# A change to a kernel

A Trainium2 kernel in raw Bass. Each change is traced through the code before it is run; then its result is given, and at the end why.

## The inputs

The reference program's inputs, by name, type and shape:

~~~text
x: float32 [32, 64, 128]
ctx_1024: float32 [32, 64, 128]
fside_Bx16xSxS2_0: float32 [32, 16, 64, 64]
L0_xattn_Wq1: float32 [16, 128, 8]
L0_xattn_Wk1: float32 [16, 128, 8]
L0_xattn_Wv1: float32 [16, 128, 8]
L0_xattn_Wq2: float32 [16, 128, 8]
L0_xattn_Wk2: float32 [16, 128, 8]
L0_xattn_Wv2: float32 [16, 128, 8]
L0_xattn_ln1_g: float32 [128]
L0_xattn_ln1_b: float32 [128]
L0_xattn_ln2_g: float32 [128]
L0_xattn_ln2_b: float32 [128]
L0_xattn_ln3_g: float32 [128]
L0_xattn_ln3_b: float32 [128]
L0_xattn_fc1_w: float32 [128, 128]
L0_xattn_fc1_b: float32 [128]
L0_xattn_fc2_w: float32 [128, 128]
L0_xattn_fc2_b: float32 [128]
L1_xattn_wq: float32 [128, 1024]
L1_xattn_bq: float32 [1024]
L1_xattn_wk: float32 [128, 1024]
L1_xattn_bk: float32 [1024]
L1_xattn_wv: float32 [128, 1024]
L1_xattn_bv: float32 [1024]
L1_xattn_wo: float32 [1024, 128]
L1_xattn_bo: float32 [128]
L1_xattn_ln_g: float32 [128]
L1_xattn_ln_b: float32 [128]
~~~

## The kernel

This version passes the check below.

~~~python
from contextlib import ExitStack
import numpy as np
import concourse.bass as bass
from concourse import mybir
F32 = mybir.dt.float32
BF16 = mybir.dt.bfloat16
F32R = mybir.dt.float32r
ALU = mybir.AluOpType
ACT = mybir.ActivationFunctionType
AX = mybir.AxisListType
P = 128
B, S, D, H = 32, 64, 128, 16
PAIRS = B // 2
DK0 = D // H
DK1 = 64
HD = H * DK1
J = H // 2
HALF = H * S // 2
EPS0, EPS1 = 1e-5, 1e-6
BIG = -1e30
SLOT = 16
CONST = dict(ident=P, blockones=P, hmask=H, vmask=P, row1=1, power=1, eps0=1, eps1=1)
def constants():
    p = np.arange(P)
    c = {
        "ident": np.eye(P),
        "blockones": p[:, None] // S == p[None] // S,
        "hmask": p[:, None] // DK0 == np.arange(H)[None],
        "vmask": p[:, None] // S == (np.arange(P)[None] // DK0) % 2,
        "row1": p[:, None] % S + 1,
        "power": np.full((P, 1), -0.5),
        "eps0": np.full((P, 1), EPS0),
        "eps1": np.full((P, 1), EPS1),
    }
    return np.concatenate([c[k].astype(np.float32) for k in CONST], axis=1)
def bass_two_blocks(nc, consts, columns, x, xT, ctxn, ctxT, fs, Wq1, Wk1, Wv1, Wq2, Wk2, Wv2, fc1T, fc2T,
                    vecs, fc1b, wq, wk, wvT, wo, bq, bk, bv, out):
    with ExitStack() as stack:
        def sb(name, shape, dt=F32):
            return stack.enter_context(nc.sbuf_tensor(name, shape, dt))
        def ps(name):
            return stack.enter_context(nc.psum_tensor(name, [P, HALF], F32))
        def sem(name):
            return stack.enter_context(nc.semaphore(name))
        cst = sb("cst", [P, sum(CONST.values())])
        at, cut = {}, 0
        for k, w in CONST.items():
            at[k] = cst[:, cut:cut + w]
            cut += w
        ident = at["ident"]
        bones = sb("bones", [P, P], BF16)
        bigid = sb("bigid", [P, P], BF16)
        iota_f, iota = sb("iota_f", [P, S * H]), sb("iota", [P, S, H], BF16)
        W = {}
        for n in ("Wq1", "Wk1", "Wv1", "Wq2", "Wk2", "Wv2", "fc1T", "fc2T"):
            W[n] = sb(n + "_sb", [P, P])
        wq_sb, wk_sb = sb("wq_sb", [P, HD]), sb("wk_sb", [P, HD])
        wvT_sb, wo_sb = sb("wvT_sb", [P, J, D]), sb("wo_sb", [P, J, D])
        wvo_hi, wvo_lo = sb("wvo_hi", [P, 2, J, D], F32R), sb("wvo_lo", [P, 2, J, D], F32R)
        VEC = ("ln1_g", "ln1_b", "ln2_g", "ln2_b", "ln3_g", "ln3_b", "ln_g", "ln_b", "bo", "fc2_b")
        vec_sb = sb("vec_sb", [P, len(VEC), D])
        vec = {n: vec_sb[:, k, :] for k, n in enumerate(VEC)}
        fc1b_sb = sb("fc1b_sb", [P, 1])
        bq_sb, bk_sb, bv_sb = (sb(n, [P, J]) for n in ("bq_sb", "bk_sb", "bv_sb"))
        bq8 = sb("bq8", [P, J])
        obias = sb("obias", [P, D])
        w_self, w_columns, w_block0, w_block1, w_fold = (
            sem(n) for n in ("w_self", "w_columns", "w_block0", "w_block1", "w_fold"))
        ready, zeroed = sem("ready"), sem("zeroed")
        bvo_ready, wvo_ready, wvo_high, wvo_split = (
            sem(n) for n in ("bvo_ready", "wvo_ready", "wvo_high", "wvo_split"))
        class Chain:
            pass
        def attention(name):
            a = Chain()
            a.E, a.X = ps(name + "_E"), ps(name + "_X")
            a.qk = sb(name + "_qk", [P, 2, P])
            a.kblk = sb(name + "_kblk", [P, H, P])
            a.q0 = sb(name + "_q0", [P, 2, H])
            a.nz = sb(name + "_nz", [P, H], BF16)
            a.thr = sb(name + "_thr", [P, H], BF16)
            a.lenpos = sb(name + "_lenpos", [P, H])
            a.mask = sb(name + "_mask", [P, S, H], BF16)
            a.mx = sb(name + "_mx", [P, H])
            a.S = sb(name + "_S", [P, H * S])
            a.V = sb(name + "_V", [P, 2, H, SLOT])
            a.PT = sb(name + "_PT", [P, H * S])
            a.zT = sb(name + "_zT", [P, 2, P])
            a.den = sb(name + "_den", [P, H])
            a.rd = sb(name + "_rd", [P, H])
            a.zn = sb(name + "_zn", [P, D])
            a.s_qkv = sem(name + "_qkv")
            a.s_qk = sem(name + "_qk")
            a.s_q0 = sem(name + "_q0")
            a.s_v = sem(name + "_v")
            a.s_kblk = sem(name + "_kblk")
            a.s_e0 = sem(name + "_e0")
            a.s_nz = sem(name + "_nz")
            a.s_cnt = sem(name + "_cnt")
            a.s_thr = sem(name + "_thr")
            a.s_mask = sem(name + "_mask")
            a.s_e = sem(name + "_e")
            a.s_max = sem(name + "_max")
            a.s_sub = sem(name + "_sub")
            a.s_p = sem(name + "_p")
            a.s_pt = sem(name + "_pt")
            a.s_pts = sem(name + "_pts")
            a.s_zt = sem(name + "_zt")
            a.s_zts = sem(name + "_zts")
            a.s_z = sem(name + "_z")
            a.s_zn = sem(name + "_zn")
            return a
        def norm(name, g, b, eps, out_ap):
            l = Chain()
            l.y = sb(name + "_y", [P, D])
            l.st = sb(name + "_st", [P, 6])
            l.mv = sb(name + "_mv", [P, 2])
            l.ve = sb(name + "_ve", [P, 1])
            l.rstd = sb(name + "_rstd", [P, 1])
            l.xh = sb(name + "_xh", [P, D])
            l.xg = sb(name + "_xg", [P, D])
            l.g, l.b, l.eps, l.out = vec[g], vec[b], eps, out_ap
            l.s_y, l.s_st, l.s_rstd, l.s_xh, l.s_xg, l.s_out = (
                sem(name + "_" + s) for s in ("y", "st", "rstd", "xh", "xg", "out"))
            return l
        h1 = sb("h1", [P, D + 1])
        h2 = sb("h2", [P, D])
        x2 = sb("x2", [P, D])
        osb = sb("osb", [P, D])
        A, Bc = attention("A"), attention("B")
        L1 = norm("L1", "ln1_g", "ln1_b", "eps0", h1[:, 0:D])
        L2 = norm("L2", "ln2_g", "ln2_b", "eps0", x2[:])
        L3 = norm("L3", "ln3_g", "ln3_b", "eps0", h2[:])
        L4 = norm("L4", "ln_g", "ln_b", "eps1", osb[:])
        A.xT, A.xn, A.am = sb("A_xT", [P, P]), sb("A_xn", [P, D]), sb("A_am", [P, 1])
        s_xTl, s_xnl, s_m0 = sem("s_xTl"), sem("s_xnl"), sem("s_m0")
        x1r = sb("x1r", [P, D + 1])
        cn, cm, xc = sb("cn", [P, D]), sb("cm", [P, D]), sb("xc", [P, 2, P])
        am1, m1 = sb("am1", [P, 1]), sb("m1", [P, 1])
        x2T, hT, ffn = sb("x2T", [P, P]), sb("hT", [P, P]), sb("ffn", [P, D])
        s_cnl, s_h1c, s_cm, s_xt, s_xts = (sem(n) for n in ("s_cnl", "s_h1c", "s_cm", "s_xt", "s_xts"))
        s_f1, s_f1s, s_f2, s_f2s, s_f3, s_ffn = (sem(n) for n in ("s_f1", "s_f1s", "s_f2", "s_f2s", "s_f3", "s_ffn"))
        C = Chain()
        C.E, C.X = [ps("C_E0"), ps("C_E1")], [ps("C_X0"), ps("C_X1")]
        cT, f = sb("cT", [P, P]), sb("f", [P, H, S])
        kst, Kz = sb("kst", [P, J, P]), sb("Kz", [P, 2, J, P])
        cT_hi, cT_lo = sb("cT_hi", [P, P], F32R), sb("cT_lo", [P, P], F32R)
        vst, VW = sb("vst", [P, 2, J, D]), sb("VW", [P, 2, J, D])
        x3T, x3r, qT = sb("x3T", [P, P]), sb("x3r", [P, D]), sb("qT", [P, J, P])
        Sc, Pc = sb("Sc", [P, H * S]), sb("Pc", [P, H * S])
        mxc, denc, rdc = sb("mxc", [P, H]), sb("denc", [P, H]), sb("rdc", [P, H])
        PTc = sb("PTc", [P, H * S])
        C.s_cTl = sem("C_cTl")
        C.s_fl = sem("C_fl")
        C.s_k = sem("C_k")
        C.s_ks = sem("C_ks")
        C.s_kz = sem("C_kz")
        C.s_v = sem("C_v")
        C.s_vs = sem("C_vs")
        C.s_vz = sem("C_vz")
        C.s_chi = sem("C_chi")
        C.s_clo = sem("C_clo")
        C.s_x3t = sem("C_x3t")
        C.s_x3ts = sem("C_x3ts")
        C.s_x3r = sem("C_x3r")
        C.s_q = sem("C_q")
        C.s_qs = sem("C_qs")
        C.s_e = sem("C_e")
        C.s_s = sem("C_s")
        C.s_max = sem("C_max")
        C.s_sub = sem("C_sub")
        C.s_p = sem("C_p")
        C.s_den = sem("C_den")
        C.s_rd = sem("C_rd")
        C.s_nrm = sem("C_nrm")
        C.s_pt = sem("C_pt")
        C.s_pts = sem("C_pts")
        C.s_o = sem("C_o")
        s_st = sem("s_stored")
        passed, sp_passed = sem("passed"), sem("sp_passed")
        def first_pair(n):
            return isinstance(n, int) and n == 0
        def second_pair(n):
            return isinstance(n, int) and n == 1
        def reused(n):
            return not isinstance(n, int) or n > 0
        def heads(ap):
            return ap.rearrange("p (h t) -> p h t", t=S)
        def run(eng, steps, body_counts):
            first, last = body_counts
            def body(i):
                for chain, step, ahead in ORDER:
                    fn = steps.get(chain + "." + step)
                    n = i + ahead
                    if fn and not (isinstance(n, int) and not 0 <= n < PAIRS):
                        fn(n)
            for i in range(-AHEAD, first):
                body(i)
            with eng.Fori(first, last) as i:
                body(i)
            for i in range(last, PAIRS):
                body(i)
        ENG = (1, PAIRS - AHEAD)
        SPR = (1, PAIRS - AHEAD - 1)
        block = stack.enter_context(nc.Block())
        @block.sync
        def _(sp):
            def pair(ap, n):
                return ap[bass.ds(n * P, P), :]
            def load_x(n):
                if reused(n):
                    sp.wait_ge(A.s_qkv, n)
                sp.dma_start(A.xT[:], xT[:, bass.ds(n * P, P)]).then_inc(s_xTl, 16)
                if reused(n):
                    sp.wait_ge(L1.s_y, n)
                sp.dma_start(A.xn[:], pair(x, n)).then_inc(s_xnl, 16)
            def load_cn(n):
                if reused(n):
                    sp.wait_ge(s_cm, 3 * n)
                sp.dma_start(cn[:], pair(ctxn, n)).then_inc(s_cnl, 16)
            def load_c(n):
                if reused(n):
                    sp.wait_ge(C.s_v, 4 * n)
                    sp.sem_inc(sp_passed, 1)
                sp.dma_start(cT[:], ctxT[:, bass.ds(n * P, P)]).then_inc(C.s_cTl, 16)
            def load_f(n):
                if reused(n):
                    sp.wait_ge(C.s_s, 2 * n)
                sp.dma_start(f[:].rearrange("p h t -> p (h t)"), pair(fs, n)).then_inc(C.s_fl, 16)
            load_x(0)
            for n, ap in (("Wq1", Wq1), ("Wk1", Wk1), ("Wv1", Wv1)):
                sp.dma_start(W[n][:], ap).then_inc(w_self, 16)
            sp.dma_start(cst[:], consts).then_inc(w_self, 16)
            sp.dma_start(iota_f[:], columns.to_broadcast([P, S * H])).then_inc(w_columns, 16)
            for n, ap in (("Wq2", Wq2), ("Wk2", Wk2), ("Wv2", Wv2), ("fc1T", fc1T), ("fc2T", fc2T)):
                sp.dma_start(W[n][:], ap).then_inc(w_block0, 16)
            sp.dma_start(vec_sb[:], vecs.rearrange("(o v) d -> o v d", o=1).to_broadcast([P, len(VEC), D])
                         ).then_inc(w_block0, 16)
            sp.dma_start(fc1b_sb[:], fc1b).then_inc(w_block0, 16)
            load_cn(0)
            for t, ap in ((bq_sb, bq), (bk_sb, bk), (bv_sb, bv)):
                sp.dma_start(t[:], ap).then_inc(w_block0, 16)
            for t, ap in ((wvT_sb, wvT), (wo_sb, wo)):
                sp.dma_start(t[:], ap.rearrange("(j p) d -> p j d", p=P)).then_inc(w_fold, 16)
            for t, ap in ((wk_sb, wk), (wq_sb, wq)):
                sp.dma_start(t[:], ap).then_inc(w_block1, 16)
            load_c(0)
            load_f(0)
            def next_pair(load):
                def step(n):
                    if isinstance(n, int) and n + 1 >= PAIRS:
                        return
                    load(n + 1)
                return step
            def kz(n):
                sp.wait_ge(C.s_ks, 2 * n + 2)
                if reused(n):
                    sp.wait_ge(C.s_e, 2 * n)
                if first_pair(n):
                    sp.wait_ge(zeroed, 1)
                for hl in range(2):
                    r = slice(64 * hl, 64 * hl + 64)
                    sp.dma_start(Kz[r, hl], kst[r]).then_inc(C.s_kz, 16)
            def vz(n):
                if reused(n):
                    sp.wait_ge(C.s_o, 2 * n)
                sp.wait_ge(C.s_vs, 4 * n + 4)
                for hl in range(2):
                    for b in range(2):
                        sp.dma_start(VW[S * hl:S * hl + S, b], vst[S * b:S * b + S, hl]).then_inc(C.s_vz, 16)
            def store(n):
                sp.wait_ge(L4.s_out, n + 1)
                sp.dma_start(pair(out, n), osb[:]).then_inc(s_st, 16)
            run(sp, {"A.loadx": next_pair(load_x), "B.loadc": next_pair(load_cn), "C.loadc": next_pair(load_c),
                     "C.loadf": next_pair(load_f), "C.kz": kz, "C.vz": vz, "C.store": store}, SPR)
            sp.wait_ge(s_st, 16 * PAIRS)
        @block.tensor
        def _(pe):
            mm, tr = nc.tensor.matmul, nc.tensor.transpose
            def fold_weights():
                pe.wait_ge(w_fold, 16 * 2)
                for hl in range(2):
                    r = slice(DK1 * hl, DK1 * hl + DK1)
                    for j in range(J):
                        bank = (C.X, C.E)[hl][j // 4]
                        last = mm(bank[:, (j % 4) * P:(j % 4 + 1) * P], wvT_sb[r, j], wo_sb[r, j], start=True,
                                  stop=True)
                last.then_inc(wvo_ready, 1)
            def qkv(a, wqkv, xq, xkv):
                def step(n):
                    if a is A:
                        pe.wait_ge(s_xTl, 16 * n + 16)
                        if reused(n):
                            pe.wait_ge(A.s_zn, 3 * n)
                    else:
                        pe.wait_ge(s_xts, n + 1)
                        if first_pair(n):
                            pe.wait_ge(w_block0, 16 * 10)
                    mm(a.X[:, 0:P], wqkv[0][:], xq, start=True, stop=True)
                    mm(a.X[:, P:2 * P], wqkv[1][:], xkv, start=True, stop=True)
                    for b in range(2):
                        for r in range(2):
                            last = mm(a.X[S * r:S * r + S, (2 + b) * P:(3 + b) * P], xkv[:, S * b:S * b + S],
                                      wqkv[2][:], start=True, stop=True)
                    last.then_inc(a.s_qkv, 1)
                    if a is A and second_pair(n):
                        fold_weights()
                return step
            def e0(a):
                def step(n):
                    pe.wait_ge(a.s_q0, 2 * n + 2)
                    if reused(n):
                        pe.wait_ge(a.s_zts, n)
                    for b in range(2):
                        last = mm(a.E[S * b:S * b + S, 0:H], a.qk[:, 1, S * b:S * b + S], a.q0[:, b], start=True,
                                  stop=True)
                    last.then_inc(a.s_e0, 1)
                return step
            def cnt(a):
                def step(n):
                    pe.wait_ge(a.s_nz, n + 1)
                    mm(a.E[:, H:2 * H], bones[:], a.nz[:], start=True, stop=True).then_inc(a.s_cnt, 1)
                return step
            def energy(a, hf):
                def step(n):
                    pe.wait_ge(a.s_kblk, 2 * n + 1 + hf)
                    if hf == 0:
                        pe.wait_ge(a.s_thr, 2 * n + 2)
                    else:
                        pe.wait_ge(a.s_sub, 2 * n + 1)
                    for b in range(2):
                        mm(a.E[S * b:S * b + S, :], a.qk[:, 0, S * b:S * b + S],
                           a.kblk[:, 8 * hf:8 * hf + 8, S * b:S * b + S], start=True, stop=False,
                           skip_group_check=True)
                    pe.wait_ge(a.s_mask, n + 1)
                    mm(a.E[:, :], bigid[:], a.mask[:, :, 8 * hf:8 * hf + 8].rearrange("p t h -> p h t"),
                       start=False, stop=True, skip_group_check=True).then_inc(a.s_e, 1)
                return step
            def pt(a, hf):
                def step(n):
                    pe.wait_ge(a.s_p, 2 * n + 1 + hf)
                    if hf == 0:
                        pe.wait_ge(a.s_v, 2 * n + 2)
                    else:
                        pe.wait_ge(a.s_pts, 2 * n + 1)
                    for j in range(4):
                        last = tr(a.X[:, j * P:(j + 1) * P], a.S[:, (4 * hf + j) * P:(4 * hf + j + 1) * P], ident)
                    last.then_inc(a.s_pt, 1)
                return step
            def pv(a, hf):
                def step(n):
                    pe.wait_ge(a.s_pts, 2 * n + 1 + hf)
                    pe.wait_ge(a.s_sub, 2 * n + 2)
                    for j in range(4 * hf, 4 * hf + 4):
                        for b in range(2):
                            q = 32 * (j % 4)
                            c = (j // 4) * P + S * b
                            last = mm(a.E[q:q + 32, c:c + S], a.V[:, b, 2 * j:2 * j + 2].rearrange("p a c -> p (a c)"),
                                      a.PT[:, j * P + S * b:j * P + S * b + S], start=True, stop=True)
                    last.then_inc(a.s_zt, 1)
                return step
            def z(a):
                def step(n):
                    pe.wait_ge(a.s_zts, n + 1)
                    for c in range(2):
                        last = tr(a.X[:, c * P:(c + 1) * P], a.zT[:, c], ident)
                    last.then_inc(a.s_z, 1)
                return step
            def b_tr(n):
                pe.wait_ge(s_cm, 3 * n + 3)
                if reused(n):
                    pe.wait_ge(s_ffn, n)
                tr(Bc.X[:, 0:P], x1r[:, 0:D], ident)
                tr(Bc.X[:, P:2 * P], cm[:], ident).then_inc(s_xt, 1)
            def f1(n):
                pe.wait_ge(L2.s_out, n + 1)
                tr(Bc.X[:, 0:P], x2[:], ident).then_inc(s_f1, 1)
            def f2(n):
                pe.wait_ge(s_f1s, n + 1)
                mm(Bc.E[:, 0:P], W["fc1T"][:], x2T[:], start=True, stop=True).then_inc(s_f2, 1)
            def f3(n):
                pe.wait_ge(s_f2s, n + 1)
                mm(Bc.X[:, 0:P], hT[:], W["fc2T"][:], start=True, stop=True).then_inc(s_f3, 1)
            def c_k(g):
                def step(n):
                    if g == 0:
                        pe.wait_ge(C.s_cTl, 16 * n + 16)
                    if g == 0 and first_pair(n):
                        pe.wait_ge(w_block0, 16 * 10)
                        pe.wait_ge(wvo_split, 4)
                        for j in range(J):
                            last = mm(C.E[0][:, 0:D], bv_sb[:, j:j + 1].to_broadcast([P, P]), wo_sb[:, j],
                                      start=(j == 0), stop=(j == J - 1))
                        last.then_inc(bvo_ready, 1)
                        pe.wait_ge(w_block1, 16 * 2)
                    if reused(n):
                        pe.wait_ge(C.s_vs, 4 * n)
                    for j in range(4):
                        c = (4 * g + j) * P
                        last = mm(C.X[g][:, j * P:(j + 1) * P], wk_sb[:, c:c + P], cT[:], start=True, stop=True)
                    last.then_inc(C.s_k, 1)
                return step
            def c_v(m):
                hl, q = m // 2, m % 2
                def step(n):
                    pe.wait_ge(C.s_clo, n + 1)
                    if hl == 0:
                        pe.wait_ge(C.s_ks, 2 * n + 1 + q)
                    else:
                        pe.wait_ge(C.s_vs, 4 * n + 1 + q)
                    hi, lo = (w[:, hl, 4 * q:4 * q + 4].rearrange("p j d -> p (j d)") for w in (wvo_hi, wvo_lo))
                    mm(C.X[q][:, :], cT_hi[:], hi, start=True, stop=False)
                    mm(C.X[q][:, :], cT_hi[:], lo, start=False, stop=False)
                    mm(C.X[q][:, :], cT_lo[:], hi, start=False, stop=True).then_inc(C.s_v, 1)
                return step
            def c_x3t(n):
                pe.wait_ge(L3.s_out, n + 1)
                if reused(n):
                    pe.wait_ge(L4.s_y, n)
                if first_pair(n):
                    pe.wait_ge(bvo_ready, 2)
                tr(C.E[0][:, 0:P], h2[:], ident).then_inc(C.s_x3t, 1)
            def c_q(g):
                def step(n):
                    pe.wait_ge(C.s_x3ts, n + 1)
                    for j in range(4):
                        c = (4 * g + j) * P
                        last = mm(C.E[g][:, j * P:(j + 1) * P], wq_sb[:, c:c + P], x3T[:], start=True, stop=True)
                    last.then_inc(C.s_q, 1)
                return step
            def c_e(g):
                def step(n):
                    pe.wait_ge(C.s_qs, 2 * n + 1 + g)
                    if g == 0:
                        pe.wait_ge(C.s_kz, 32 * n + 32)
                    for j in range(4):
                        for b in range(2):
                            last = mm(C.E[g][S * b:S * b + S, j * P:(j + 1) * P], qT[:, 4 * g + j, S * b:S * b + S],
                                      Kz[:, :, 4 * g + j, S * b:S * b + S], start=True, stop=True)
                    last.then_inc(C.s_e, 1)
                return step
            def c_pt(g):
                def step(n):
                    pe.wait_ge(C.s_nrm, 2 * n + 1 + g)
                    for j in range(4):
                        c = (4 * g + j) * P
                        last = tr(C.E[g][:, j * P:(j + 1) * P], Pc[:, c:c + P], ident)
                    last.then_inc(C.s_pt, 1)
                return step
            def c_o(g):
                def step(n):
                    pe.wait_ge(C.s_pts, 2 * n + 1 + g)
                    if g == 0:
                        pe.wait_ge(C.s_vz, 64 * n + 64)
                    for j in range(4 * g, 4 * g + 4):
                        for b in range(2):
                            c = j * P + S * b
                            last = mm(C.E[0][S * b:S * b + S, 0:D], PTc[:, c:c + S], VW[:, b, j],
                                      start=(j == 0), stop=(j == J - 1), skip_group_check=True)
                    last.then_inc(C.s_o, 1)
                return step
            steps = {"B.tr": b_tr, "B.f1": f1, "B.f2": f2, "B.f3": f3, "C.x3t": c_x3t,
                     "A.qkv": qkv(A, [W[n] for n in ("Wq1", "Wk1", "Wv1")], A.xT[:], A.xT[:]),
                     "B.qkv": qkv(Bc, [W[n] for n in ("Wq2", "Wk2", "Wv2")], xc[:, 0], xc[:, 1])}
            for g in range(2):
                steps |= {f"C.k_{g}": c_k(g), f"C.v_{g}": c_v(g), f"C.v_{g + 2}": c_v(g + 2),
                          f"C.q_{g}": c_q(g), f"C.e_{g}": c_e(g), f"C.pt_{g}": c_pt(g), f"C.o_{g}": c_o(g)}
            for nm, a in (("A", A), ("B", Bc)):
                steps |= {nm + ".e0": e0(a), nm + ".cnt": cnt(a), nm + ".e_0": energy(a, 0), nm + ".e_1": energy(a, 1),
                          nm + ".pt_0": pt(a, 0), nm + ".pt_1": pt(a, 1),
                          nm + ".pv_0": pv(a, 0), nm + ".pv_1": pv(a, 1), nm + ".z": z(a)}
            pe.wait_ge(w_self, 16 * 4)
            run(pe, steps, ENG)
        @block.scalar
        def _(act):
            def copy_folded():
                act.wait_ge(wvo_ready, 1)
                for hl in range(2):
                    for q in range(2):
                        act.copy(wvo_hi[:, hl, 4 * q:4 * q + 4].rearrange("p j d -> p (j d)"),
                                 (C.X, C.E)[hl][q][:, :]).then_inc(wvo_high, 1)
            def qk(a):
                def step(n):
                    act.wait_ge(a.s_qkv, n + 1)
                    act.copy(a.qk[:].rearrange("p a c -> p (a c)"), a.X[:, 0:2 * P]).then_inc(a.s_qk, 1)
                    if a is A and second_pair(n):
                        copy_folded()
                return step
            def exp(a, hf):
                def step(n):
                    act.wait_ge(a.s_sub, 2 * n + 1 + hf)
                    v = a.S[:, hf * HALF:(hf + 1) * HALF]
                    act.activation(v, v, ACT.Exp, scale=float(DK0) ** -0.5).then_inc(a.s_p, 1)
                return step
            def pts(a, hf):
                def step(n):
                    act.wait_ge(a.s_pt, 2 * n + 1 + hf)
                    act.copy(a.PT[:, hf * HALF:(hf + 1) * HALF], a.X[:, :]).then_inc(a.s_pts, 1)
                return step
            def zts(a):
                def step(n):
                    act.wait_ge(a.s_zt, 2 * n + 2)
                    act.copy(a.zT[:].rearrange("p a c -> p (a c)"), a.E[:, 0:2 * P]).then_inc(a.s_zts, 1)
                return step
            def h1c(n):
                act.wait_ge(L1.s_out, n + 1)
                act.wait_ge(s_m0, 2 * n + 2)
                if reused(n):
                    act.wait_ge(L3.s_y, n)
                act.copy(x1r[:], h1[:]).then_inc(s_h1c, 1)
            def xts(n):
                act.wait_ge(s_xt, n + 1)
                act.copy(xc[:].rearrange("p a c -> p (a c)"), Bc.X[:, 0:2 * P]).then_inc(s_xts, 1)
            def f1s(n):
                act.wait_ge(s_f1, n + 1)
                act.copy(x2T[:], Bc.X[:, 0:P]).then_inc(s_f1s, 1)
            def f2s(n):
                act.wait_ge(s_f2, n + 1)
                if first_pair(n):
                    act.wait_ge(w_block0, 16 * 10)
                act.activation(hT[:], Bc.E[:, 0:P], ACT.Relu, bias=fc1b_sb[:, 0:1]).then_inc(s_f2s, 1)
            def chi(n):
                act.wait_ge(C.s_cTl, 16 * n + 16)
                if reused(n):
                    act.wait_ge(C.s_v, 4 * n)
                act.copy(cT_hi[:], cT[:]).then_inc(C.s_chi, 1)
            def vs(m):
                hl, q = m // 2, m % 2
                def step(n):
                    act.wait_ge(C.s_v, 4 * n + 1 + m)
                    if m == 0 and reused(n):
                        act.wait_ge(C.s_vz, 64 * n)
                    act.copy(vst[:, hl, 4 * q:4 * q + 4].rearrange("p j d -> p (j d)"), C.X[q][:, :]
                             ).then_inc(C.s_vs, 1)
                return step
            def x3ts(n):
                act.wait_ge(C.s_x3t, n + 1)
                act.copy(x3T[:], C.E[0][:, 0:P]).then_inc(C.s_x3ts, 1)
            def qs(g):
                def step(n):
                    act.wait_ge(C.s_q, 2 * n + 1 + g)
                    for j in range(4):
                        last = act.activation(qT[:, 4 * g + j], C.E[g][:, j * P:(j + 1) * P], ACT.Identity,
                                              bias=bq8[:, 4 * g + j:4 * g + j + 1], scale=float(DK1) ** -0.5)
                    last.then_inc(C.s_qs, 1)
                return step
            def c_exp(g):
                def step(n):
                    act.wait_ge(C.s_sub, 2 * n + 1 + g)
                    act.activation(Pc[:, g * HALF:(g + 1) * HALF], Sc[:, g * HALF:(g + 1) * HALF],
                                   ACT.Exp).then_inc(C.s_p, 1)
                return step
            def c_pts(g):
                def step(n):
                    act.wait_ge(C.s_pt, 2 * n + 1 + g)
                    act.copy(PTc[:, g * HALF:(g + 1) * HALF], C.E[g][:, :]).then_inc(C.s_pts, 1)
                return step
            steps = {"B.h1c": h1c, "B.xts": xts, "B.f1s": f1s, "B.f2s": f2s, "C.x3ts": x3ts, "C.chi": chi}
            for nm, a in (("A", A), ("B", Bc)):
                steps |= {nm + ".qk": qk(a), nm + ".exp_0": exp(a, 0), nm + ".exp_1": exp(a, 1),
                          nm + ".pts_0": pts(a, 0), nm + ".pts_1": pts(a, 1), nm + ".zts": zts(a)}
            for g in range(2):
                steps |= {f"C.vs_{g}": vs(g), f"C.vs_{g + 2}": vs(g + 2), f"C.qs_{g}": qs(g),
                          f"C.exp_{g}": c_exp(g), f"C.pts_{g}": c_pts(g)}
            run(act, steps, ENG)
        @block.vector
        def _(dve):
            tt, ts = dve.tensor_tensor, dve.tensor_scalar
            dve.memset(A.V[:], 0.0).then_inc(ready, 1)
            dve.memset(Bc.V[:], 0.0).then_inc(ready, 1)
            dve.wait_ge(w_self, 16 * 4)
            dve.wait_ge(ready, 2)
            for a in (A, Bc):
                dve.tensor_copy(a.V[:, :, :, DK0:DK0 + 1].rearrange("p b (j l) o -> p (b j) (l o)", l=2),
                                at["vmask"].rearrange("p (j l k) -> p j l k", l=2, k=DK0)[:, :, :, 0]
                                [:, 0:1].to_broadcast([P, 2 * J, 2]))
            dve.tensor_copy(bones[:], at["blockones"])
            ts(bigid[:], ident, BIG, None, ALU.mult)
            dve.wait_ge(w_columns, 16)
            dve.tensor_copy(iota[:].rearrange("p t h -> p (t h)"), iota_f[:]).then_inc(ready, 1)
            def split_folded():
                for hl in range(2):
                    for q in range(2):
                        dve.wait_ge(wvo_high, 2 * hl + q + 1)
                        hi, lo = (w[:, hl, 4 * q:4 * q + 4].rearrange("p j d -> p (j d)") for w in (wvo_hi, wvo_lo))
                        tt(lo, (C.X, C.E)[hl][q][:, :], hi, ALU.subtract).then_inc(wvo_split, 1)
            def q0(a):
                def step(n):
                    dve.wait_ge(a.s_qk, n + 1)
                    for b in range(2):
                        ts(a.q0[:, b], at["hmask"], a.qk[:, 0, S * b:S * b + 1], None, ALU.mult).then_inc(a.s_q0, 1)
                    if a is A and second_pair(n):
                        split_folded()
                return step
            def v(a):
                def step(n):
                    dve.wait_ge(a.s_qk, n + 1)
                    for b in range(2):
                        tt(a.V[:, b, :, 0:DK0], a.X[:, (2 + b) * P:(3 + b) * P].rearrange("p (h k) -> p h k", k=DK0),
                           at["vmask"].rearrange("p (h k) -> p h k", k=DK0), ALU.mult).then_inc(a.s_v, 1)
                return step
            def nz(a):
                def step(n):
                    dve.wait_ge(a.s_e0, n + 1)
                    ts(a.nz[:], a.E[:, 0:H], 0.0, None, ALU.not_equal).then_inc(a.s_nz, 1)
                return step
            def thr(a, causal):
                def step(n):
                    dve.wait_ge(a.s_cnt, n + 1)
                    if causal:
                        ts(a.thr[:], a.E[:, H:2 * H], at["row1"], None, ALU.min).then_inc(a.s_thr, 1)
                    else:
                        dve.tensor_copy(a.thr[:], a.E[:, H:2 * H]).then_inc(a.s_thr, 1)
                    ts(a.lenpos[:], a.E[:, H:2 * H], 0.0, None, ALU.is_gt).then_inc(a.s_thr, 1)
                    dve.wait_ge(a.s_thr, 2 * n + 1)
                    if first_pair(n):
                        dve.wait_ge(ready, 3)
                    tt(a.mask[:], iota[:], a.thr[:].unsqueeze(1).to_broadcast([P, S, H]),
                       ALU.is_ge).then_inc(a.s_mask, 1)
                return step
            def maximum(a, hf):
                def step(n):
                    dve.wait_ge(a.s_e, 2 * n + 1 + hf)
                    m = a.mx[:, 8 * hf:8 * hf + 8]
                    dve.tensor_reduce(m, heads(a.E[:, :]), AX.X, ALU.max).then_inc(a.s_max, 1)
                return step
            def sub(a, hf):
                def step(n):
                    m = a.mx[:, 8 * hf:8 * hf + 8]
                    dve.wait_ge(a.s_max, 2 * n + 1 + hf)
                    tt(heads(a.S[:, hf * HALF:(hf + 1) * HALF]), heads(a.E[:, :]),
                       m.unsqueeze(2).to_broadcast([P, 8, S]), ALU.subtract).then_inc(a.s_sub, 1)
                return step
            def zn(a):
                def step(n):
                    dve.wait_ge(a.s_z, n + 1)
                    zv = a.X[:, 0:2 * P].rearrange("p (h c) -> p h c", c=SLOT)
                    tt(a.den[:], zv[:, :, DK0], a.lenpos[:], ALU.mult).then_inc(a.s_zn, 1)
                    dve.wait_ge(a.s_zn, 3 * n + 1)
                    dve.reciprocal(a.rd[:], a.den[:]).then_inc(a.s_zn, 1)
                    dve.wait_ge(a.s_zn, 3 * n + 2)
                    tt(a.zn[:].rearrange("p (h k) -> p h k", k=DK0), zv[:, :, 0:DK0],
                       a.rd[:].unsqueeze(2).to_broadcast([P, H, DK0]), ALU.mult).then_inc(a.s_zn, 1)
                return step
            def y(a, l, m, res):
                def step(n):
                    dve.wait_ge(a.s_zn, 3 * n + 3)
                    dve.scalar_tensor_tensor(l.y[:], a.zn[:], m, res, ALU.mult, ALU.add).then_inc(l.s_y, 1)
                return step
            def stats(l):
                def step(n):
                    dve.wait_ge(l.s_y, n + 1)
                    dve.bn_stats(l.st[:], l.y[:]).then_inc(l.s_st, 1)
                    dve.wait_ge(l.s_st, 2 * n + 1)
                    dve.sem_inc(passed, 1)
                    dve.bn_aggr(l.mv[:], l.st[:]).then_inc(l.s_st, 1)
                return step
            def xh(l):
                def step(n):
                    dve.wait_ge(l.s_rstd, 2 * n + 2)
                    ts(l.xh[:], l.y[:], l.mv[:, 0:1], l.rstd[:, 0:1], ALU.subtract, ALU.mult).then_inc(l.s_xh, 1)
                return step
            def m0(n):
                dve.wait_ge(s_xnl, 16 * n + 16)
                if reused(n):
                    dve.wait_ge(s_h1c, n)
                dve.tensor_reduce(A.am[:], A.xn[:], AX.X, ALU.max, apply_absolute_value=True).then_inc(s_m0, 1)
                dve.wait_ge(s_m0, 2 * n + 1)
                ts(h1[:, D:D + 1], A.am[:], 0.0, None, ALU.is_gt).then_inc(s_m0, 1)
            def b_cm(n):
                dve.wait_ge(s_h1c, n + 1)
                dve.wait_ge(s_cnl, 16 * n + 16)
                dve.tensor_reduce(am1[:], x1r[:, 0:D], AX.X, ALU.max, apply_absolute_value=True).then_inc(s_cm, 1)
                dve.wait_ge(s_cm, 3 * n + 1)
                ts(m1[:], am1[:], 0.0, None, ALU.is_gt).then_inc(s_cm, 1)
                dve.wait_ge(s_cm, 3 * n + 2)
                ts(cm[:], cn[:], m1[:, 0:1], None, ALU.mult).then_inc(s_cm, 1)
            def b_y3(n):
                dve.wait_ge(s_f3, n + 1)
                tt(ffn[:], Bc.X[:, 0:P], vec["fc2_b"], ALU.add).then_inc(s_ffn, 1)
                dve.wait_ge(s_ffn, n + 1)
                dve.scalar_tensor_tensor(L3.y[:], ffn[:], x1r[:, D:D + 1], x2[:], ALU.mult, ALU.add
                                         ).then_inc(L3.s_y, 1)
            def ks(g):
                def step(n):
                    if g == 0 and first_pair(n):
                        dve.wait_ge(w_block0, 16 * 10)
                        ts(bq8[:], bq_sb[:], float(DK1) ** -0.5, None, ALU.mult)
                        dve.wait_ge(bvo_ready, 1)
                        tt(obias[:], C.E[0][:, 0:D], vec["bo"], ALU.add).then_inc(bvo_ready, 1)
                    dve.wait_ge(C.s_k, 2 * n + 1 + g)
                    if reused(n):
                        dve.wait_ge(C.s_kz, 32 * n)
                    tt(kst[:, 4 * g:4 * g + 4], C.X[g][:, :].rearrange("p (j t) -> p j t", t=P),
                       bk_sb[:, 4 * g:4 * g + 4].unsqueeze(2).to_broadcast([P, 4, P]), ALU.add).then_inc(C.s_ks, 1)
                return step
            def fadd(g):
                def step(n):
                    dve.wait_ge(C.s_e, 2 * n + 1 + g)
                    if g == 0:
                        dve.wait_ge(C.s_fl, 16 * n + 16)
                    sc = Sc[:, g * HALF:(g + 1) * HALF]
                    dve.scalar_tensor_tensor(sc, f[:].rearrange("p h t -> p (h t)")[:, g * HALF:(g + 1) * HALF], 2.0,
                                             C.E[g][:, :], ALU.mult, ALU.add).then_inc(C.s_s, 1)
                return step
            def c_max(g):
                def step(n):
                    sc = Sc[:, g * HALF:(g + 1) * HALF]
                    dve.wait_ge(C.s_s, 2 * n + 1 + g)
                    dve.tensor_reduce(mxc[:, 8 * g:8 * g + 8], heads(sc), AX.X, ALU.max).then_inc(C.s_max, 1)
                return step
            def den(g):
                def step(n):
                    dve.wait_ge(C.s_p, 2 * n + 1 + g)
                    d = denc[:, 8 * g:8 * g + 8]
                    dve.tensor_reduce(d, heads(Pc[:, g * HALF:(g + 1) * HALF]), AX.X, ALU.add).then_inc(C.s_den, 1)
                    dve.wait_ge(C.s_den, 2 * n + 1 + g)
                    dve.reciprocal(rdc[:, 8 * g:8 * g + 8], d).then_inc(C.s_rd, 1)
                return step
            def nrm(g):
                def step(n):
                    dve.wait_ge(C.s_rd, 2 * n + 1 + g)
                    pr = heads(Pc[:, g * HALF:(g + 1) * HALF])
                    tt(pr, pr, rdc[:, 8 * g:8 * g + 8].unsqueeze(2).to_broadcast([P, 8, S]),
                       ALU.mult).then_inc(C.s_nrm, 1)
                return step
            def c_y(n):
                dve.wait_ge(C.s_o, 2 * n + 2)
                dve.wait_ge(C.s_x3r, n + 1)
                if reused(n):
                    dve.wait_ge(L4.s_xh, n)
                tt(L4.y[:], C.E[0][:, 0:D], x3r[:], ALU.add).then_inc(L4.s_y, 1)
            steps = {"A.m0": m0, "B.cm": b_cm, "B.y3": b_y3, "C.y": c_y,
                     "A.thr": thr(A, True), "B.thr": thr(Bc, False),
                     "A.y": y(A, L1, h1[:, D:D + 1], A.xn[:]), "B.y": y(Bc, L2, m1[:, 0:1], x1r[:, 0:D])}
            for k, l in (("A.", L1), ("B.", L2), ("B.3", L3), ("C.", L4)):
                steps |= {k + "st": stats(l), k + "xh": xh(l)}
            for nm, a in (("A", A), ("B", Bc)):
                steps |= {nm + ".q0": q0(a), nm + ".vz": v(a), nm + ".nz": nz(a), nm + ".zn": zn(a),
                          nm + ".max_0": maximum(a, 0), nm + ".max_1": maximum(a, 1),
                          nm + ".sub_0": sub(a, 0), nm + ".sub_1": sub(a, 1)}
            for g in range(2):
                steps |= {f"C.ks_{g}": ks(g), f"C.fadd_{g}": fadd(g), f"C.max_{g}": c_max(g), f"C.den_{g}": den(g),
                          f"C.nrm_{g}": nrm(g)}
            run(dve, steps, ENG)
        @block.gpsimd
        def _(pool):
            tt, ts = pool.tensor_tensor, pool.tensor_scalar
            pool.memset(Kz[:], 0.0).then_inc(zeroed, 1)
            def kblk(a, hf):
                def step(n):
                    pool.wait_ge(a.s_qk, n + 1)
                    tt(a.kblk[:, 8 * hf:8 * hf + 8], a.qk[:, 1].unsqueeze(1).to_broadcast([P, 8, P]),
                       at["hmask"][:, 8 * hf:8 * hf + 8].unsqueeze(2).to_broadcast([P, 8, P]),
                       ALU.mult).then_inc(a.s_kblk, 1)
                return step
            def rstd(l):
                def step(n):
                    pool.wait_ge(l.s_st, 2 * n + 2)
                    tt(l.ve[:], l.mv[:, 1:2], at[l.eps], ALU.add).then_inc(l.s_rstd, 1)
                    pool.wait_ge(l.s_rstd, 2 * n + 1)
                    tt(l.rstd[:], l.ve[:], at["power"], ALU.pow).then_inc(l.s_rstd, 1)
                return step
            def gb(l, *free):
                def step(n):
                    if first_pair(n):
                        pool.wait_ge(w_block0, 16 * 10)
                    pool.wait_ge(l.s_xh, n + 1)
                    tt(l.xg[:], l.xh[:], l.g, ALU.mult).then_inc(l.s_xg, 1)
                    pool.wait_ge(l.s_xg, n + 1)
                    if reused(n):
                        for readers, per in free:
                            pool.wait_ge(readers, per * n)
                    tt(l.out, l.xg[:], l.b, ALU.add).then_inc(l.s_out, 1)
                return step
            def x3c(n):
                pool.wait_ge(L3.s_out, n + 1)
                if reused(n):
                    pool.wait_ge(L4.s_y, n)
                if first_pair(n):
                    pool.wait_ge(bvo_ready, 2)
                tt(x3r[:], h2[:], obias[:], ALU.add).then_inc(C.s_x3r, 1)
            def clo(n):
                pool.wait_ge(C.s_chi, n + 1)
                tt(cT_lo[:], cT[:], cT_hi[:], ALU.subtract).then_inc(C.s_clo, 1)
            def c_sub(g):
                def step(n):
                    pool.wait_ge(C.s_max, 2 * n + 1 + g)
                    v = heads(Sc[:, g * HALF:(g + 1) * HALF])
                    tt(v, v, mxc[:, 8 * g:8 * g + 8].unsqueeze(2).to_broadcast([P, 8, S]),
                       ALU.subtract).then_inc(C.s_sub, 1)
                return step
            steps = {"C.x3c": x3c, "C.clo": clo, "C.sub_0": c_sub(0), "C.sub_1": c_sub(1),
                     "A.kblk_0": kblk(A, 0), "A.kblk_1": kblk(A, 1), "B.kblk_0": kblk(Bc, 0), "B.kblk_1": kblk(Bc, 1),
                     "A.gb": gb(L1, (s_h1c, 1)),
                     "B.gb": gb(L2, (L3.s_y, 1)),
                     "B.3gb": gb(L3, (C.s_x3r, 1), (C.s_x3t, 1)),
                     "C.gb": gb(L4, (s_st, 16))}
            for k, l in (("A.", L1), ("B.", L2), ("B.3", L3), ("C.", L4)):
                steps[k + "rstd"] = rstd(l)
            pool.wait_ge(w_self, 16 * 4)
            run(pool, steps, ENG)
TURN = """
A.m0+2 B.h1c+1 C.vs_3+0 B.3xh+0 C.vz+0 B.cm+1 A.qkv+2 B.3gb+0 B.loadc+1 A.qk+2 C.x3c+0 C.x3t+0 B.tr+1 A.q0+2
C.x3ts+0 B.xts+1 C.q_0+0 B.qkv+1 A.vz+2 B.qk+1 A.e0+2 B.q0+1 C.qs_0+0 C.q_1+0 A.kblk_0+2 B.vz+1 A.nz+2
B.e0+1 C.qs_1+0 B.kblk_0+1 A.kblk_1+2 C.e_0+0 B.nz+1 A.cnt+2 B.kblk_1+1 C.fadd_0+0 A.thr+2 C.e_1+0 B.cnt+1
C.max_0+0 A.e_0+2 B.thr+1 B.e_0+1 C.sub_0+0 A.max_0+2 C.fadd_1+0 B.max_0+1 C.max_1+0 A.sub_0+2 B.sub_0+1
C.exp_0+0 A.e_1+2 C.sub_1+0 B.e_1+1 A.exp_0+2 B.exp_0+1 C.den_0+0 B.max_1+1 A.max_1+2 C.nrm_0+0 C.exp_1+0
B.pt_0+1 A.pt_0+2 B.sub_1+1 C.den_1+0 C.loadc+0 C.loadf+0 C.pt_0+0 A.sub_1+2 B.exp_1+1 C.nrm_1+0 C.pts_0+0
B.pts_0+1 A.exp_1+2 B.pt_1+1 A.pts_0+2 C.pt_1+0 B.pts_1+1 C.o_0+0 A.pt_1+2 C.pts_1+0 B.pv_0+1 A.pts_1+2
C.chi+1 B.pv_1+1 C.clo+1 B.zts+1 A.pv_0+2 C.k_0+1 C.o_1+0 B.z+1 A.pv_1+2 B.zn+1 C.k_1+1 C.ks_0+1 A.zts+2
B.y+1 C.v_0+1 C.y+0 A.z+2 B.st+1 C.ks_1+1 C.kz+1 C.v_1+1 B.rstd+1 A.zn+2 C.st+0 B.xh+1 A.y+2 C.rstd+0
C.vs_0+1 B.gb+1 A.loadx+2 B.f1+1 C.xh+0 C.vs_1+1 A.st+2 B.f1s+1 C.v_2+1 B.f2+1 C.gb+0 A.rstd+2 B.f2s+1
C.store+0 C.v_3+1 A.xh+2 B.f3+1 A.gb+2 B.y3+1 C.vs_2+1 B.3st+1 B.3rstd+1
"""
ORDER = [(w[0], w[2:].split("+")[0], int(w.split("+")[1])) for w in TURN.split()]
AHEAD = max(k for _, _, k in ORDER)
_OUT = ((B, S, D), "float32")
def kernel(**inputs):
    import concourse.bacc as _bacc
    from concourse.bass_utils import run_bass_kernel_spmd as _run
    g = {k: np.asarray(v) for k, v in inputs.items()}
    L0 = {k[9:]: v for k, v in g.items() if k.startswith("L0_xattn_")}
    L1 = {k[9:]: v for k, v in g.items() if k.startswith("L1_xattn_")}
    T = B * S
    x, c, fs = g["x"], g["ctx_1024"], g["fside_Bx16xSxS2_0"]
    def col(v):
        return v.reshape(J, P).T
    arrays = {
        "consts": constants(),
        "columns": np.repeat(np.arange(S), H)[None].astype(np.float32),
        "x": x.reshape(T, D), "xT": x.reshape(T, D).T, "ctxn": c.reshape(T, D), "ctxT": c.reshape(T, D).T,
        "fs": fs.transpose(0, 2, 1, 3).reshape(T, H * S),
        **{n: L0[n].transpose(1, 0, 2).reshape(D, D) for n in ("Wq1", "Wk1", "Wv1", "Wq2", "Wk2", "Wv2")},
        "fc1T": L0["fc1_w"].T, "fc2T": L0["fc2_w"].T,
        "vecs": np.stack([L0["ln1_g"], L0["ln1_b"], L0["ln2_g"], L0["ln2_b"], L0["ln3_g"], L0["ln3_b"], L1["ln_g"],
                          L1["ln_b"], L1["bo"], L0["fc2_b"]]),
        "fc1b": L0["fc1_b"].reshape(D, 1),
        "wq": L1["wq"], "wk": L1["wk"], "wvT": L1["wv"].T, "wo": L1["wo"],
        "bq": col(L1["bq"]), "bk": col(L1["bk"]), "bv": col(L1["bv"]),
    }
    nc = _bacc.Bacc("TRN2", target_bir_lowering=False, num_devices=1)
    named, args = {}, []
    for name, a in arrays.items():
        a = np.ascontiguousarray(a)
        named[f"in_{name}"] = a
        args.append(nc.dram_tensor(f"in_{name}", a.shape, mybir.dt.from_np(a.dtype), kind="ExternalInput").ap())
    args.append(nc.dram_tensor("out_0", (T, D), F32, kind="ExternalOutput").ap())
    bass_two_blocks(nc, *args)
    r = _run(nc, [named], core_ids=[0])
    return r.results[0]["out_0"].reshape(_OUT[0])
~~~

## The check

Each version is built for the chip and then run in the instruction-level simulator with its race detector on. The run must end, and the outputs must be finite and agree with the reference within bounds. A version can fail by a data race, a semaphore race, a deadlock, NaN or inf, wrong values, a read of memory that it has not written, or a refusal by the build. The simulator fills memory that was never written with NaN and refuses most reads of bytes that still belong to an earlier tile. The race detector takes semaphore waits and drains, with what follows from them, as order. Queue order serves between TensorE's matmuls and transposes, except in the row-tile case below; on another engine it does not order a compute instruction's write after an earlier compute instruction's read, whatever the distance. It also counts as data races, when nothing orders them, two engines on one PSUM bank and 32-partition quadrant, reads included; two matmuls from different row tiles of one tiling mode into one bank and quadrant; and two Pool instructions in which different Q7 cores both read or both write the same 16 partitions, the cores being counted from each operand's start partition. A wait on an engine's compute instruction covers its earlier compute instructions. Most reads of SBUF or PSUM bytes last written under another tensor's name are refused, padding included.

## Change 1, to the kernel above

~~~diff
--- before.py
+++ after.py
@@ -232,6 +232,8 @@
                 sp.dma_start(W[n][:], ap).then_inc(w_self, 16)
             sp.dma_start(cst[:], consts).then_inc(w_self, 16)
             sp.dma_start(iota_f[:], columns.to_broadcast([P, S * H])).then_inc(w_columns, 16)
+            for t, ap in ((wvT_sb, wvT), (wo_sb, wo)):
+                sp.dma_start(t[:], ap.rearrange("(j p) d -> p j d", p=P)).then_inc(w_fold, 16)
             for n, ap in (("Wq2", Wq2), ("Wk2", Wk2), ("Wv2", Wv2), ("fc1T", fc1T), ("fc2T", fc2T)):
                 sp.dma_start(W[n][:], ap).then_inc(w_block0, 16)
             sp.dma_start(vec_sb[:], vecs.rearrange("(o v) d -> o v d", o=1).to_broadcast([P, len(VEC), D])
@@ -240,8 +242,6 @@
             load_cn(0)
             for t, ap in ((bq_sb, bq), (bk_sb, bk), (bv_sb, bv)):
                 sp.dma_start(t[:], ap).then_inc(w_block0, 16)
-            for t, ap in ((wvT_sb, wvT), (wo_sb, wo)):
-                sp.dma_start(t[:], ap.rearrange("(j p) d -> p j d", p=P)).then_inc(w_fold, 16)
             for t, ap in ((wk_sb, wk), (wq_sb, wq)):
                 sp.dma_start(t[:], ap).then_inc(w_block1, 16)
             load_c(0)
@@ -277,14 +277,14 @@
         @block.tensor
         def _(pe):
             mm, tr = nc.tensor.matmul, nc.tensor.transpose
-            def fold_weights():
-                pe.wait_ge(w_fold, 16 * 2)
-                for hl in range(2):
-                    r = slice(DK1 * hl, DK1 * hl + DK1)
-                    for j in range(J):
-                        bank = (C.X, C.E)[hl][j // 4]
-                        last = mm(bank[:, (j % 4) * P:(j % 4 + 1) * P], wvT_sb[r, j], wo_sb[r, j], start=True,
-                                  stop=True)
+            def fold_weights(part):
+                if part == 0:
+                    pe.wait_ge(w_fold, 16 * 2)
+                hl, q = part // 2, part % 2
+                r = slice(DK1 * hl, DK1 * hl + DK1)
+                for j in range(4):
+                    last = mm((C.X, C.E)[hl][q][:, j * P:(j + 1) * P], wvT_sb[r, 4 * q + j], wo_sb[r, 4 * q + j],
+                              start=True, stop=True)
                 last.then_inc(wvo_ready, 1)
             def qkv(a, wqkv, xq, xkv):
                 def step(n):
@@ -304,7 +304,7 @@
                                       wqkv[2][:], start=True, stop=True)
                     last.then_inc(a.s_qkv, 1)
                     if a is A and second_pair(n):
-                        fold_weights()
+                        fold_weights(0)
                 return step
             def e0(a):
                 def step(n):
@@ -315,6 +315,8 @@
                         last = mm(a.E[S * b:S * b + S, 0:H], a.qk[:, 1, S * b:S * b + S], a.q0[:, b], start=True,
                                   stop=True)
                     last.then_inc(a.s_e0, 1)
+                    if a is A and second_pair(n):
+                        fold_weights(1)
                 return step
             def cnt(a):
                 def step(n):
@@ -335,6 +337,8 @@
                     pe.wait_ge(a.s_mask, n + 1)
                     mm(a.E[:, :], bigid[:], a.mask[:, :, 8 * hf:8 * hf + 8].rearrange("p t h -> p h t"),
                        start=False, stop=True, skip_group_check=True).then_inc(a.s_e, 1)
+                    if a is A and second_pair(n):
+                        fold_weights(2 + hf)
                 return step
             def pt(a, hf):
                 def step(n):
@@ -473,29 +477,30 @@
             run(pe, steps, ENG)
         @block.scalar
         def _(act):
-            def copy_folded():
-                act.wait_ge(wvo_ready, 1)
-                for hl in range(2):
-                    for q in range(2):
-                        act.copy(wvo_hi[:, hl, 4 * q:4 * q + 4].rearrange("p j d -> p (j d)"),
-                                 (C.X, C.E)[hl][q][:, :]).then_inc(wvo_high, 1)
+            def copy_folded(part):
+                act.wait_ge(wvo_ready, part + 1)
+                hl, q = part // 2, part % 2
+                act.copy(wvo_hi[:, hl, 4 * q:4 * q + 4].rearrange("p j d -> p (j d)"),
+                         (C.X, C.E)[hl][q][:, :]).then_inc(wvo_high, 1)
             def qk(a):
                 def step(n):
                     act.wait_ge(a.s_qkv, n + 1)
                     act.copy(a.qk[:].rearrange("p a c -> p (a c)"), a.X[:, 0:2 * P]).then_inc(a.s_qk, 1)
-                    if a is A and second_pair(n):
-                        copy_folded()
                 return step
             def exp(a, hf):
                 def step(n):
                     act.wait_ge(a.s_sub, 2 * n + 1 + hf)
                     v = a.S[:, hf * HALF:(hf + 1) * HALF]
                     act.activation(v, v, ACT.Exp, scale=float(DK0) ** -0.5).then_inc(a.s_p, 1)
+                    if a is A and second_pair(n):
+                        copy_folded(hf)
                 return step
             def pts(a, hf):
                 def step(n):
                     act.wait_ge(a.s_pt, 2 * n + 1 + hf)
                     act.copy(a.PT[:, hf * HALF:(hf + 1) * HALF], a.X[:, :]).then_inc(a.s_pts, 1)
+                    if a is A and second_pair(n):
+                        copy_folded(2 + hf)
                 return step
             def zts(a):
                 def step(n):
@@ -589,8 +594,6 @@
                     dve.wait_ge(a.s_qk, n + 1)
                     for b in range(2):
                         ts(a.q0[:, b], at["hmask"], a.qk[:, 0, S * b:S * b + 1], None, ALU.mult).then_inc(a.s_q0, 1)
-                    if a is A and second_pair(n):
-                        split_folded()
                 return step
             def v(a):
                 def step(n):
@@ -641,6 +644,8 @@
                     dve.wait_ge(a.s_zn, 3 * n + 2)
                     tt(a.zn[:].rearrange("p (h k) -> p h k", k=DK0), zv[:, :, 0:DK0],
                        a.rd[:].unsqueeze(2).to_broadcast([P, H, DK0]), ALU.mult).then_inc(a.s_zn, 1)
+                    if a is A and second_pair(n):
+                        split_folded()
                 return step
             def y(a, l, m, res):
                 def step(n):
~~~

### Trace

1. The hunks in order.
 - SP preamble: the `wvT_sb` and `wo_sb` loads (`w_fold`) move ahead of the `w_block0` loads.
 - PE: `fold_weights(part)` does four matmuls per part into `(C.X, C.E)[hl][q]` and increments `wvo_ready` once per part. Part 0 runs after `A.qkv`, part 1 after `A.e0`, parts 2 and 3 after `A.e_0` and `A.e_1`, all at n=1.
 - ACT: `copy_folded(part)` waits `wvo_ready` at part+1. It leaves `A.qk`; parts 0 and 1 go after `A.exp_0` and `A.exp_1`, parts 2 and 3 after `A.pts_0` and `A.pts_1`.
 - DVE: `split_folded()` leaves `A.q0` and goes to the end of `zn(a)` for A at n=1. Its four waits on `wvo_high` are unchanged.

2. SP. Does the move leave any wait short? `w_fold` still gets two increments of 16, and the only waiter asks for `16 * 2`, the full total. `w_block0` still has 5 + 1 + 1 + 3 = 10 transfers, matching `16 * 10`. No transfer reads what another writes, and the two destinations have no earlier users. This is harmless.

3. Fold indices.
 - Part 0 has hl=0, q=0: `C.X[0]`, weights j 0..3, partitions 0..63.
 - Part 1 has q=1: `C.X[1]`, j 4..7, partitions 0..63.
 - Parts 2 and 3 have hl=1: `C.E[0]` and `C.E[1]`, partitions 64..127.
 
 The old code used bank `j // 4` and columns `(j % 4) * P`, so the bytes are the same. Could two row tiles meet in one bank? The hl=0 tiles touch only C.X and the hl=1 tiles only C.E, so no bank sees both. The surrounding A matmuls write A.E or A.X, which are other banks.

4. `wvo_ready` values. PE reaches 1 after `A.qkv`, 2 after `A.e0`, 3 after `A.e_0`, 4 after `A.e_1`. ACT waits for 1, 2, 3, 4 in `exp_0`, `exp_1`, `pts_0`, `pts_1`. A single engine increments the semaphore, and each wait covers exactly the part that is copied. Is a part issued later than ACT needs it? `A.exp_1` follows `A.sub_1`, which needs `A.e_1`, so part 1 is long issued. `A.pts_0` and `A.pts_1` need `A.pt_0` and `A.pt_1`, and both of those PE steps follow `A.e_1` in `TURN`. ACT is not stuck here.

5. PSUM sharing during the fold. ACT reads `C.X[0]` while PE may write `C.X[1]` or C.E, which are different banks. DVE reads bank part p only after `dve.wait_ge(wvo_high, 2 * hl + q + 1)`, so ACT's read of that bank has finished. No other C step runs before `C.k_0` at n=0, because C steps with +0 are skipped while n is negative. The banks have no other users in this window.

6. Where is the fold consumed? In `c_k(0)`, at n=0: `pe.wait_ge(wvo_split, 4)`. `AHEAD` is 2, so `run` starts at i=-2. At i=-2, A has n=0 and everything with +1 has n=-1, skipped. At i=-1, A has n=1, B has n=0 and `C.k_0+1` has n=0. Both the fold and its consumer therefore fall in the same unrolled body, i=-1, and the order within `TURN` decides.

7. The relevant stretch of `TURN` is: `A.pv_0+2 C.k_0+1 C.o_1+0 B.z+1 A.pv_1+2 B.zn+1 C.k_1+1 C.ks_0+1 A.zts+2 B.y+1 C.v_0+1 C.y+0 A.z+2 ... A.zn+2`. On PE at i=-1 this gives A.pv_0(1), C.k_0(0), B.z(0), A.pv_1(1), C.k_1(0), C.v_0(0), A.z(1). PE cannot pass the wait in C.k_0(0) to reach B.z(0) or A.z(1).

8. Who raises `wvo_split`? Only `split_folded` does, now after A.zn(1) on DVE. A.zn(1) begins with `dve.wait_ge(a.s_z, n + 1)`, which is A.s_z >= 2. The only increments of A.s_z are in `z(a)`: A.z(0) at i=-2 gives 1, and A.z(1) at i=-1 would give 2. A.z(1) stands behind C.k_0(0) on PE. So PE waits for `wvo_split` 4, DVE for A.s_z 2, and the increment for the latter is behind the PE wait.

9. Can DVE even get as far as A.zn(1)? Before it come B.zn(0), C.ks_0(0) and others. B.zn(0) waits for B.s_z >= 1, which comes from B.z(0), also behind C.k_0(0). DVE already stops there, with `wvo_split` at 0. C.ks_0(0) waits on `bvo_ready` 1, which PE issues only after the same `wvo_split` wait. All three lead back to the one PE wait.

10. Could the preamble body at i=-2 have run the split early? There A.zn runs with n=0, and `second_pair(0)` is false. Nothing else calls `split_folded`, since the call in `q0` is removed. In the old place, A.q0(1) came well before C.k_0(0) in the turn and needed only `A.qk` and the fold copies, with no PE step behind C.k_0.

11. Weighing. The loads, indices, banks and the `wvo_ready` and `wvo_high` counts hold, and no race is visible before the stop. The cycle PE C.k_0(0) → `wvo_split` → DVE A.zn(1) → A.s_z → PE A.z(1) is fixed by program order and holds on every schedule. It is met in the second unrolled body, before any output is stored. The forecast is a deadlock.

Verdict before the run: it deadlocks (chance of passing: 2 in 100).

### Result

The version deadlocked.

~~~text
DeadlockException: Deadlock detected!
simulate(): machine quiescent with 54 timeline(s) still parked — deadlock:
  core 0 I-1264: parked on SemWait { wait: SyncWait { sync_type: semaphore, id: 127, ant_name: Some("A_zt"), wait_mode: sem_ge_imm, wait_value: Some(4), wait_reg: None }, receive_overhead_ns: 8 }
  core 0 I-1642: parked on SemWait { wait: SyncWait { sync_type: semaphore, id: 149, ant_name: Some("B_z"), wait_mode: sem_ge_imm, wait_value: Some(1), wait_reg: None }, receive_overhead_ns: 7 }
[cut]
~~~

## Trying a fix

Steps 8 and 9 found it. `B_z` at least 1 is DVE in B.zn(0); `A_zt` at least 4 is ACT in A.zts(1), whose A.pv_1(1) also sits behind C.k_0(0). The split must precede B.zn(0); the end of A.sub_1(1) qualifies. The message is cut.

~~~diff
--- before.py
+++ after.py
@@ -634,4 +634,6 @@
                     tt(heads(a.S[:, hf * HALF:(hf + 1) * HALF]), heads(a.E[:, :]),
                        m.unsqueeze(2).to_broadcast([P, 8, S]), ALU.subtract).then_inc(a.s_sub, 1)
+                    if a is A and hf == 1 and second_pair(n):
+                        split_folded()
                 return step
             def zn(a):
@@ -645,6 +647,4 @@
                     tt(a.zn[:].rearrange("p (h k) -> p h k", k=DK0), zv[:, :, 0:DK0],
                        a.rd[:].unsqueeze(2).to_broadcast([P, H, DK0]), ALU.mult).then_inc(a.s_zn, 1)
-                    if a is A and second_pair(n):
-                        split_folded()
                 return step
             def y(a, l, m, res):
~~~

After A.sub_1(1), DVE waits for `wvo_high` 4. ACT gets there through A.pts_1(1), and PE issues A.pt_1(1) before C.k_0(0); neither needs a later DVE step, so `wvo_split` reaches 4. The new risk is a cycle through B.exp_1(0) or B.pt_1(0), but B.sub_1(0) precedes A.sub_1(1) on DVE. Counts and bank order stay the same. A race hidden by the deadlock remains possible but unlikely. Chance of passing: 93 in 100.

The patched version passed the check.

The pass confirms that `wvo_split` reaches 4 with the split at the end of A.sub_1(1); the patched version was not run on a chip. The patch cures the fault and keeps the fold and its copies in parts. It gives up only the split's place after A.zn(1): DVE now waits for the last copy, in A.pts_1(1), before B.zn(0). The two hunks were run only together.

## Why change 1 failed

The rule that decides the case comes from the code: an engine's program does not go past its own wait. Before the change, the split in A.q0(1) needed no PE step behind C.k_0(0), which protected `pe.wait_ge(wvo_split, 4)`. A chip would likely hang too (not run): the Trainium skill's page on debugging hangs names an unsatisfiable set of semaphore waits as a usual cause.

The trace in hindsight. The forecast was right, and for the true cause. Steps 6 to 8 decided it, by placing split and consumer in body i=-1 and `A.z` behind `C.k_0` on PE. Step 9 went further and named the DVE stop that the message prints.

Step 5 is false where it says "No other C step runs before `C.k_0` at n=0". `C.chi+1` and `C.clo+1` stand before `C.k_0+1` in `TURN` and run with n=0 in body i=-1. They touch only `cT`, `cT_hi` and `cT_lo`, so the claim about the banks stands. The step is also false where it lets PE write `C.X[1]` while ACT reads `C.X[0]`: part 1 is ahead of A.e_0(1) on PE, and that copy follows A.exp_0(1), which depends on A.e_0(1). Only the writes to C.E can overlap it, and they are in other banks.

The trace did not follow ACT to `A.zts`, the other printed wait. The deadlocked run does not settle its findings of no race, since the split never ran in it. The patched version passed with the fold, the copies and the SP move as the change has them, and the check found no race there.

To carry over. When a job that another engine waits for is moved, find where its last increment and the consumer's wait fall in their engines' programs. Then check that neither the increment nor any wait ahead of it needs, directly or through other engines, work queued behind the consumer's wait.
